# A change to a kernel

A Trainium2 kernel in raw Bass. Each change is traced through the code before it is run; then its result is given, and at the end why.

## The inputs

From the reference program:

~~~python
kernel_name = 'mk_flamingo_gated_d1_seqx_r4_f0c29f'
~~~

The reference program's inputs, by name, type and shape:

~~~text
x: float32 [64, 128, 512]
ctx_2048: float32 [64, 128, 512]
g_xattn: float32 [1]
g_ffn: float32 [1]
L0_xattn_Wh: float32 [4, 128, 128]
L0_xattn_wg_w: float32 [512, 512]
L0_xattn_wo_w: float32 [512, 512]
L0_xattn_gn_gamma: float32 [512]
L0_xattn_gn_beta: float32 [512]
L0_ffn_gate_w: float32 [1408, 512]
L0_ffn_up_w: float32 [1408, 512]
L0_ffn_down_w: float32 [512, 1408]
L0_ffn_gate_s: float32 [1408]
L0_ffn_up_s: float32 [1408]
L0_ffn_down_s: float32 [512]
~~~

## The kernel

This version passes the check below. Parts that the changes do not touch are left out, as marked.

~~~python
import numpy as np
import concourse.bass as bass
from concourse import mybir
from contextlib import ExitStack
B, S, D, H, HD, NI = 64, 128, 512, 4, 128, 11
INTER = NI * 128
NG = B // 4
LATE = B - 4
SEMAPHORES = (
    ["xf", "eye", "whr", "whr2", "wgr", "cols", "rows", "dec", "wor", "wor3", "dld", "outb", "lowld", "vld"]
    + [f"xl{i}" for i in range(4)]
    + [f"{name}{i}" for name in ("ct", "vst", "wst", "wl", "xa", "x1s", "res", "out") for i in range(2)]
    + ["wys", "wyl", "x2s", "x2l"]
    + [f"scr{c}" for c in range(12)] + [f"wld{c}" for c in range(8)]
    + ["ones", "eps", "rs", "rs2", "cthi", "ctlo"]
    + ["G", "tbx", "tbw", "tb2", "z", "v", "w", "lows", "o", "wo", "gm", "um", "dn"]
    + ["tbxh", "tbwh", "tb2h", "Ghi", "whhi", "cthf", "zhi", "wghi", "vev", "wev", "vhi", "wohi", "tg", "si", "hhi"]
    + ["st", "mv", "xn", "tbxe", "tbwe", "tb2e", "Glo", "whlo", "ctlf", "zlo", "wglo", "acc", "and", "low", "lowm"]
    + ["ad", "ahi", "alo", "flag", "vlo", "vlop", "wolo", "y1", "y2", "wy", "wylo", "wyb", "x2b", "x1", "st2", "mv2", "xn2", "ds", "h", "hlo"]
    + ["oe", "of"])
class Program:
    def __init__(self, engine, s):
        self.engine, self.s, self.seen = engine, s, {}
    def wait_ge(self, name, value):
        if self.seen.get(name, 0) < value:
            self.seen[name] = value
            self.engine.wait_ge(self.s[name], value)
def ctl(g, h):
    return 4 * g + h - 1
def first_step(q):
    return 15 * (q - 2) // 4 - 1
def pieces(n):
    return [(q, n - first_step(q)) for q in range(2, B // 2) if 0 <= n - first_step(q) <= 9]
def slot_free(p, n):
    g, j = divmod(n, 15)
    if j < 11:
        p.wait_ge("h", 11 * g + j + 1)
    else:
        p.wait_ge("oe", 4 * g + j - 11 + 1)
def gated_layer(nc, x, ctx_t, wh, wh_t, wg, wo, gate_t, up_t, down_t, cols, rows, decay, eye, out):
    f32, f32r, u32, i32 = mybir.dt.float32, mybir.dt.float32r, mybir.dt.uint32, mybir.dt.int32
    ALU = mybir.AluOpType
    ACT = mybir.ActivationFunctionType
    AX = mybir.AxisListType
    stack = ExitStack()
    with stack:
        def sb(name, shape, dt=f32):
            return stack.enter_context(nc.sbuf_tensor(name, shape, dt))
        def f(ap):
            return ap.bitcast(f32)
        gate = sb("gate", [128, 4, INTER], f32r)
        up = sb("up", [128, 4, INTER], f32r)
        xreg = sb("xreg", [128, NI * 512], f32r)
        wgs = [xreg[:, 2048 * i:2048 * i + 2048].rearrange("p (k n) -> p k n", k=4) for i in range(2)]
        gs_ = [xreg[:, 4096 + 512 * i:4608 + 512 * i].rearrange("p (h n) -> p h n", h=4) for i in range(2)]
        g4 = [xreg[:, 4096 + 512 * i:4608 + 512 * i] for i in range(2)]
        misc = sb("misc", [128, 1216])
        acc = misc[:, 0:512].rearrange("p (h n) -> p h n", h=4)
        stg = misc[:, 512:1216]
        tbuf = misc[:, 0:1024].rearrange("p (t n) -> p t n", t=2)
        turned = [sb(f"turned{i}", [128, 4, 256]) for i in range(2)]
        xbuf = sb("xbuf", [128, 2, 512])
        down = xreg[:, 0:NI * 512].rearrange("p (i n) -> p i n", i=NI)
# ... lines 64 to 66 left out
        def part(kib, n, **dims):
            v = reg[:, 256 * kib:256 * kib + n * int(np.prod(list(dims.values())))]
            names = list(dims)
            return v.rearrange(f"p ({' '.join(names)} n) -> p {' '.join(names)} n", **dims)
        xnt = [[part(16 * b + 8 * i, 512, k=4) for i in range(2)] for b in range(2)]
        whs = part(32, 128, q=2, h=4)
        zt = part(36, 512, q=2, h=4)
        ct = [[part(52 + 16 * b + 8 * i, 512, h=4) for i in range(2)] for b in range(2)]
        def wh_and_z(q, h, b):
            at = 8192 + 512 * q + 128 * h
            apart = 1024 + 1536 * q + 384 * h + 128 * b
            return reg[:, at:at + 2 * apart].rearrange("p (a n) -> p a n", a=2)[:, :, 0:128]
        hid = [part(22 * i, 512, i=NI) for i in range(2)]
        vs_later = [part(52 + 4 * i, 512, b=2) for i in range(2)]
# ... lines 81 to 107 left out
        ps = [stack.enter_context(nc.psum_tensor(f"ps{i}", [128, 4, 2, 128], f32)) for i in range(2)]
        banks = [p[:, 2 * i:2 * i + 2, :, :].rearrange("p a b n -> p (a b n)") for p in ps for i in range(2)]
        po = stack.enter_context(nc.psum_tensor("po", [128, 2, 2, 256], f32))
        ptb = stack.enter_context(nc.psum_tensor("ptb", [128, 4, 128], f32))
        pyb = stack.enter_context(nc.psum_tensor("pyb", [128, 512], f32))
        pz = [po[:, i, :, :].rearrange("p a n -> p (a n)") for i in range(2)]
        v_s = nc.dram_tensor("v_scratch", [128, B, D], f32, kind="Internal").ap()
        w_s = nc.dram_tensor("w_scratch", [128, B, D], f32, kind="Internal").ap()
        gate_s = nc.dram_tensor("gate_scratch", [D, INTER], f32, kind="Internal").ap()
        up_s = nc.dram_tensor("up_scratch", [D, INTER], f32, kind="Internal").ap()
        down_s = nc.dram_tensor("down_scratch", [INTER, D], f32, kind="Internal").ap()
        wy_s = nc.dram_tensor("wy_scratch", [2, 128, D], f32, kind="Internal").ap()
        x2_s = nc.dram_tensor("x2_scratch", [B // 2, 2, 128, D], f32, kind="Internal").ap()
        x1_s = nc.dram_tensor("x1_scratch", [128, B, D], f32, kind="Internal").ap()
# ... lines 122 to 129 left out
        def of_ps(i, half):
            return ps[i][:, 2 * half:2 * half + 2, :, :].rearrange("p a b n -> p (a b) n")
        def bank_x(t):
            return {1: of_ps(1, 0), 2: of_ps(1, 1), 3: pyb[:, :].rearrange("p (k n) -> p k n", k=4)}.get(t, ptb[:, :, :])
        def bank_y(t):
            return of_ps(0, 1) if t in (1, 3) else ptb[:, :, :]
        def xt_to(t, i):
            return xnt[t // 4 % 2][i][:, :, 128 * (t % 4):128 * (t % 4) + 128]
        def x2_to(t, i):
            return x2t[i][:, :, 128 * (t % 4):128 * (t % 4) + 128]
        def pw(t):
            return pyb[:, :] if t < LATE else banks[2 + t % 2]
        def py(t):
            if t in (1, 3):
                return banks[0]
            return ptb[:, :, :].rearrange("p k n -> p (k n)") if t % 2 else pyb[:, :]
        def vs_of(p):
            return vs_first if p == 1 else vs_later
        def wyt_of(t):
            if t in (1, 3):
                return wyt_first
            return [w[:, :, 128 * (t % 2):128 * (t % 2) + 128] for w in wyt]
        def wo_from(k):
            return xr[:, 4 + k, :] if k < 3 else stg[:, 0:512]
        def x2_pair(q, i):
            return x2t[i][:, :, 256 * (q % 2):256 * (q % 2) + 256]
        s = {name: stack.enter_context(nc.semaphore(f"s_{name}")) for name in SEMAPHORES}
        block = stack.enter_context(nc.Block())
        @block.sync
        def _(e):
            p = Program(e, s)
            def x_load(q):
                if q == 3:
                    p.wait_ge("whlo", 1)
                    p.wait_ge("G", 1)
                if q >= 4:
                    p.wait_ge("xn", 2 * q - 6)
                e.dma_start(xr[:, 2 * q % 8:2 * q % 8 + 2, :], x_v[:, 2 * q:2 * q + 2, :]).then_inc(s[f"xl{q % 4}"], 16)
            def ct_load(g, hp):
                if g == 1:
                    p.wait_ge(*(("ctlf", 2) if hp == 0 else ("ctlo", ctl(0, 3))))
                elif g:
                    p.wait_ge("ctlo", ctl(g - 1, 2 * hp + 1))
                e.dma_start(raw[:, 2 * hp:2 * hp + 2, :],
                            ct_v[:, 2 * hp:2 * hp + 2, 512 * g:512 * g + 512]).then_inc(s[f"ct{hp}"], 16)
            def v_store(t):
                p.wait_ge("vev", t + 1)
                e.dma_start(v_s[:, t, :], tmp[:, 2 + t % 2, :]).then_inc(s[f"vst{t % 2}"], 16)
            def w_store(t):
                p.wait_ge("wev", t + 1)
                e.dma_start(w_s[:, t, :], tmp[:, t % 2, :]).then_inc(s[f"wst{t % 2}"], 16)
            def low_load(c, half):
                n = 2 * c + half
                p.wait_ge("low", n)
                at = 1408 * (c - 8) + 704 * half
                e.dma_start(stg[:, :], down_flat[:, at:at + 704]).then_inc(s["lowld"], 16)
            def v_load(q):
                if q >= 4:
                    p.wait_ge("vlop", q - 3)
                elif q:
                    p.wait_ge("vlo", q)
                else:
                    p.wait_ge("ctlo", ctl(NG - 1, 3))
                p.wait_ge("vst0", 16 * (q + 1))
                p.wait_ge("vst1", 16 * (q + 1))
                e.dma_start(raw[:, 0:2, :], v_s[:, 2 * q:2 * q + 2, :]).then_inc(s["vld"], 16)
            def w_load(t):
                if t >= 6:
                    p.wait_ge("wyb", t - 5)
                elif t >= 2:
                    p.wait_ge("tbw", t - 1)
                else:
                    p.wait_ge("ctlo", ctl(NG - 1, 3))
                p.wait_ge(f"wst{t % 2}", 16 * (t // 2 + 1))
                e.dma_start(raw[:, 2 + t % 2, :], w_s[:, t, :]).then_inc(s[f"wl{t % 2}"], 16)
            def x_again(q):
                if q >= 2:
                    p.wait_ge(f"x1s{q % 2}", 16 * (q // 2))
                else:
                    p.wait_ge("xn", 2 * q + 58)
                    if q:
                        p.wait_ge("ad", 1)
                e.dma_start(xr[:, 2 * (q % 2):2 * (q % 2) + 2, :], x_v[:, 2 * q:2 * q + 2, :]).then_inc(s[f"xa{q % 2}"], 16)
            def x1_store(q):
                p.wait_ge("x1", 2 * q + 2)
                e.dma_start(x1_s[:, 2 * q:2 * q + 2, :], xr[:, 2 * (q % 2):2 * (q % 2) + 2, :]).then_inc(s[f"x1s{q % 2}"], 16)
            def residual(q):
                p.wait_ge(f"x1s{q % 2}", 16 * (q // 2 + 1))
                if q >= 2:
                    p.wait_ge(f"out{q % 2}", 16 * (q // 2))
                else:
                    p.wait_ge("wolo", 4)
                    p.wait_ge("alo", 1)
                e.dma_start(xr[:, 4 + 2 * (q % 2):6 + 2 * (q % 2), :], x1_s[:, 2 * q:2 * q + 2, :]).then_inc(s[f"res{q % 2}"], 16)
            def out_store(q):
                p.wait_ge("of", 2 * q + 2)
                e.dma_start(out_v[:, 2 * q:2 * q + 2, :], xr[:, 4 + 2 * (q % 2):6 + 2 * (q % 2), :]).then_inc(s[f"out{q % 2}"], 16)
            def wy_out(q):
                p.wait_ge("wyb", 2 * q - 2)
                if q > 2:
                    p.wait_ge("wyl", 64 * (q - 2))
                e.dma_start(wy_s.rearrange("t p n -> p t n"), tbuf).then_inc(s["wys"], 16)
            def x2_out(q):
                p.wait_ge("x2b", 2 * q - 2)
                e.dma_start(x2_s[q].rearrange("t p n -> p t n"), xbuf[:, :, :]).then_inc(s["x2s"], 16)
            def blocks_in(scratch, dst, name):
                src = scratch.rearrange("t (u r) (c a j) -> a r c (t u) j", u=4, c=4, a=4)
                for a in range(4):
                    to = dst[32 * a:32 * a + 32, :, :].rearrange("r c (x j) -> r c x j", j=32)
                    e.dma_start(to, src[a]).then_inc(s[name], 16)
            def wy_in(q):
                p.wait_ge("wys", 16 * (q - 1))
                if q > 2:
                    p.wait_ge("wylo", q - 2)
                blocks_in(wy_s, turned[0], "wyl")
            def x2_in(q):
                p.wait_ge("x2s", 16 * (q - 1))
                if q > 2:
                    p.wait_ge("tb2e", q + 2)
                blocks_in(x2_s[q], turned[1], "x2l")
            e.dma_start(xr[:, 0, :], x_v[:, 0, :]).then_inc(s["xf"], 16)
            e.dma_start(ident[:, :], eye).then_inc(s["eye"], 16)
            e.dma_start(xr[:, 1, :], x_v[:, 1, :]).then_inc(s["xl0"], 16)
            e.dma_start(xr[:, 6, :].rearrange("p (h n) -> p h n", h=4), wh_t.rearrange("h e d -> e h d")).then_inc(s["whr"], 16)
            x_load(1)
            ct_load(0, 1)
            e.dma_start(xr[:, 7, :].rearrange("p (h n) -> p h n", h=4), wh.rearrange("h d e -> d h e")).then_inc(s["whr2"], 16)
            ct_load(0, 0)
            x_load(2)
            e.dma_start(tmp[:, :, :], wg.rearrange("(k p) n -> p k n", p=128)).then_inc(s["wgr"], 16)
            x_load(3)
            e.dma_start(colsb[:, :], cols).then_inc(s["cols"], 16)
            e.dma_start(rowsb[:, :, :], rows).then_inc(s["rows"], 16)
            for g in range(NG):
                more = g + 1 < NG
                if g == 0:
                    ct_load(1, 0)
                    ct_load(1, 1)
                if g < 12:
                    src, dst, _ = chunks[g]
                    e.dma_start(dst, src).then_inc(s[f"scr{g}"], 16)
                if 1 <= g <= 8:
# ... lines 272 to 275 left out
                if not more:
# ... lines 277 to 281 left out
                    v_store(4 * g + 2)
                    w_load(0)
                    v_load(1)
                    v_store(4 * g + 3)
                    w_load(1)
                    x_again(0)
                    break
# ... lines 289 to 312 left out
                    e.dma_start(stg[:, 0:512], wo_v[:, 3, :]).then_inc(s["wor3"], 16)
            w_store(LATE - 1)
            x_again(1)
            v_load(2)
            w_store(LATE)
            w_store(LATE + 1)
            w_store(LATE + 2)
            w_load(2)
            w_load(3)
            w_load(4)
            w_load(5)
            w_store(LATE + 3)
            v_load(3)
            for c in range(8, 12):
                p.wait_ge(f"scr{c}", 16)
            p.wait_ge("w", B)
            p.wait_ge("v", B)
            p.wait_ge("ad", 1)
            e.dma_start(f(down), down_s.rearrange("(i p) n -> p i n", p=128)).then_inc(s["dld"], 16)
            for g in range(NG):
                for step in range(15):
                    if step == 0 and g:
                        out_store(2 * g - 1)
                    if step == 0 and g == 0:
                        x1_store(0)
                        x1_store(1)
                    if step == 4:
                        residual(2 * g)
                        residual(2 * g + 1)
                    for q, piece in pieces(15 * g + step):
                        if piece == 3:
                            wy_out(q)
                            if q + 1 < B // 2:
                                w_load(2 * q + 2)
                                w_load(2 * q + 3)
                            wy_in(q)
                            if q + 2 < B // 2:
                                v_load(q + 2)
                        if piece == 4:
                            x_again(q)
                        if piece == 9:
                            x2_out(q)
                            x1_store(q)
                    if g + 1 < NG and step in (9, 12):
                        x2_in(2 * g + (2 if step == 9 else 3))
                    if step == 13:
                        out_store(2 * g)
            p.wait_ge("of", B - 1)
            e.dma_start(out_v[:, B - 2, :], xr[:, 6, :]).then_inc(s["outb"], 16)
            p.wait_ge("of", B)
            e.dma_start(out_v[:, B - 1, :], xr[:, 7, :]).then_inc(s["out1"], 16)
            p.wait_ge("out0", 16 * (B // 4))
            p.wait_ge("out1", 16 * (B // 4))
            p.wait_ge("outb", 16)
        @block.scalar
        def _(e):
            p = Program(e, s)
            def xt_hi(t):
                p.wait_ge("tbx", t + 1)
                e.copy(xt_to(t, 0), bank_x(t)).then_inc(s["tbxh"])
            def z_hi(n):
                p.wait_ge("z", n + 1)
                e.copy(zt[:, 0, n % 4, :], pz[n % 2]).then_inc(s["zhi"])
            def ct_first(h):
                p.wait_ge(f"ct{h // 2}", 16)
                e.copy(ct[0][0][:, h, :], raw[:, h, :]).then_inc(s["cthf"])
            def wg_hi(k):
                p.wait_ge("wgr", 16)
                e.copy(wgs[0][:, k, :], tmp[:, k, :]).then_inc(s["wghi"])
            def v_out(t):
                p.wait_ge("v", t + 1)
                if t >= 2:
                    p.wait_ge(f"vst{t % 2}", 16 * (t // 2))
                else:
                    p.wait_ge("wglo", 3 + t)
                e.copy(tmp[:, 2 + t % 2, :].rearrange("p (h n) -> p h n", h=4), ps[t % 2][:, :, 0, :]).then_inc(s["vev"])
            def w_out(t):
                p.wait_ge("w", t + 1)
                if t >= 2:
                    p.wait_ge(f"wst{t % 2}", 16 * (t // 2))
                else:
                    p.wait_ge("wglo", t + 1)
                e.activation(tmp[:, t % 2, :], pw(t), ACT.Relu).then_inc(s["wev"])
            def v_hi(q):
                p.wait_ge("vld", 16 * (q + 1))
                if q == 0:
                    p.wait_ge("v", B - 4)
                elif q == 1:
                    p.wait_ge("w", LATE)
                else:
                    p.wait_ge("o", 1 if q == 2 else q)
                e.copy(vs_of(q)[0], raw[:, 0:2, :]).then_inc(s["vhi"])
            def wo_hi(k):
                p.wait_ge("wor" if k < 3 else "wor3", 16)
                p.wait_ge("v", B - 4)
                e.copy(wos[0][k], wo_from(k)).then_inc(s["wohi"])
            def wy_hi(t):
                p.wait_ge("tbw", t + 1)
                if t == 1:
                    p.wait_ge("w", LATE)
                elif t:
                    p.wait_ge("wo", {2: 1, 3: 2}.get(t, t))
                e.copy(wyt_of(t)[0][:, :, :], bank_y(t)).then_inc(s["tbwh"])
            def x2_hi(t):
                p.wait_ge("tb2", t + 1)
                e.copy(x2_to(t, 0), bank_y(t)).then_inc(s["tb2h"])
            def wy_pair_hi(q):
                p.wait_ge("wyl", 64 * (q - 1))
                p.wait_ge("wo", 2 * q if q > 2 else 3)
                e.copy(wyt[0][:, :, :], turned[0][:, :, :]).then_inc(s["tbwh"])
            def x2_pair_hi(q):
                p.wait_ge("x2l", 64 * (q - 1))
                p.wait_ge("um", 11 * (q // 2))
                e.copy(x2_pair(q, 0), turned[1][:, :, :]).then_inc(s["tb2h"])
            def hidden_hi(m):
                p.wait_ge("h", m + 1)
                e.copy(hid[0][:, m % 11, :], tmp[:, m % 3, :]).then_inc(s["hhi"])
            def silu(g, j):
                m, n = 11 * g + j, 15 * g + j
                p.wait_ge("gm", m + 1)
                if m >= 3:
                    p.wait_ge("hlo", m - 2)
                else:
                    p.wait_ge("wst0", 16 * (B // 2))
                    p.wait_ge("wst1", 16 * (B // 2))
                e.activation(tmp[:, m % 3, :], banks[2 * (n % 2)], ACT.Silu, scale=colsb[:, j:j + 1]).then_inc(s["si"])
# ... lines 439 to 448 left out
            for g in range(NG):
# ... lines 450 to 468 left out
                if not more:
                    v_out(4 * g + 2)
                    v_hi(0)
                    v_out(4 * g + 3)
                    for k in range(4):
                        wo_hi(k)
                    break
                xt_hi(n + 1)
                if g < NG - 2:
                    w_out(4 * g + (0 if g else 1))
                v_out(4 * g + 2)
                xt_hi(n + 2)
                if g:
                    w_out(4 * g + (1 if g < NG - 2 else 0))
                v_out(4 * g + 3)
                xt_hi(n + 3)
                w_out(4 * g + (2 if g < NG - 2 else 1))
            w_out(LATE - 1)
            p.wait_ge("cols", 16)
            e.activation(tg[:, :], colsb[:, 2 * NI:2 * NI + 2], ACT.Tanh).then_inc(s["tg"])
            v_hi(1)
            w_out(LATE)
            w_out(LATE + 1)
            w_out(LATE + 2)
            wy_hi(0)
            wy_hi(1)
            wy_hi(2)
            wy_hi(3)
            v_hi(2)
            x2_hi(0)
            x2_hi(1)
            w_out(LATE + 3)
            x2_hi(2)
            x2_hi(3)
            for g in range(NG):
                for step in range(15):
                    if 1 <= step <= 11:
                        hidden_hi(11 * g + step - 1)
                    for q, piece in pieces(15 * g + step):
                        if piece == 1 and q + 1 < B // 2:
                            v_hi(q + 1)
                        if piece == 6:
                            wy_pair_hi(q)
                    if g + 1 < NG and step in (11, 13):
                        x2_pair_hi(2 * g + (2 if step == 11 else 3))
                    if step < 11:
                        silu(g, step)
        @block.vector
        def _(e):
            p = Program(e, s)
            def stats(t):
                if t:
                    p.wait_ge(f"xl{t // 2 % 4}", 16 * (t // 8 + 1))
                else:
                    p.wait_ge("xf", 16)
                e.bn_stats(st[:, t % 4, :], xr[:, t % 8, :]).then_inc(s["st"])
                p.wait_ge("st", t + 1)
                e.bn_aggr(mv[:, t % 8, :], st[:, t % 4, :]).then_inc(s["mv"])
            def norm(t):
                p.wait_ge("rs", t + 1)
                p.wait_ge("mv", t + 1)
                if t >= 2:
                    p.wait_ge("tbx", t - 1)
                e.tensor_scalar(xn[:, t % 2, :], xr[:, t % 8, :], mv[:, t % 8, 0:1], rs[:, t % 8:t % 8 + 1],
                                ALU.subtract, ALU.mult).then_inc(s["xn"])
            def xt_lo(t):
                p.wait_ge("tbxh", t + 1)
                e.tensor_tensor(xt_to(t, 1), bank_x(t), f(xt_to(t, 0)), ALU.subtract).then_inc(s["tbxe"])
            def z_lo(n):
                p.wait_ge("zhi", n + 1)
                e.tensor_tensor(zt[:, 1, n % 4, :], pz[n % 2], f(zt[:, 0, n % 4, :]), ALU.subtract).then_inc(s["zlo"])
            def ct_first(h):
                p.wait_ge("cthf", h + 1)
                e.tensor_tensor(ct[0][1][:, h, :], raw[:, h, :], f(ct[0][0][:, h, :]), ALU.subtract).then_inc(s["ctlf"])
            def wg_lo(k):
                p.wait_ge("wghi", k + 1)
                e.tensor_tensor(wgs[1][:, k, :], tmp[:, k, :], f(wgs[0][:, k, :]), ALU.subtract).then_inc(s["wglo"])
            def v_acc(t):
                p.wait_ge("vev", t + 1)
                if t:
                    p.wait_ge("acc", t)
                    e.tensor_tensor(acc, acc, ps[t % 2][:, :, 1, :], ALU.add).then_inc(s["acc"])
                else:
                    e.tensor_copy(acc, ps[0][:, :, 1, :]).then_inc(s["acc"])
            def low_bits(c, half):
                n = 2 * c + half
                if c < 8:
                    src = chunks[c][2][:, 704 * half:704 * half + 704].bitcast(u32)
                    p.wait_ge(f"wld{c}", 16)
                else:
                    src = stg[:, :].bitcast(u32)
                    p.wait_ge("lowld", 16 * (n - 15))
                e.tensor_scalar(stg[:, :].bitcast(u32), src, 0xFFF, None, ALU.bitwise_and).then_inc(s["and"])
                p.wait_ge("and", n + 1)
                e.tensor_reduce(low[:, n:n + 1], stg[:, :].bitcast(i32), AX.X, ALU.max).then_inc(s["low"])
            def v_lo(q):
                p.wait_ge("vhi", q + 1)
                e.tensor_tensor(vs_of(q)[1], raw[:, 0:2, :], f(vs_of(q)[0]), ALU.subtract).then_inc(s["vlo"])
            def wo_lo(k):
                p.wait_ge("wohi", k + 1)
                p.wait_ge("v", B)
                e.tensor_tensor(wos[1][k], wo_from(k), f(wos[0][k]), ALU.subtract).then_inc(s["wolo"])
            def halves(ap):
                return ap.rearrange("p (a n) -> p a n", a=2)
            def y_stats(t):
                p.wait_ge("o", t // 2 + 1)
                e.bn_stats(st[:, t % 4, :], po[:, :, t % 2, :]).then_inc(s["st"])
                p.wait_ge("st", B + t + 1)
                e.bn_aggr(mv[:, t % 8, :], st[:, t % 4, :]).then_inc(s["mv"])
            yb_read = [("vst1", 16 * (B // 2))]
            def y_to(t):
                return yb if t < 4 else tbuf[:, t % 2, :]
            def y_scaled(t):
                p.wait_ge("mv", B + t + 1)
                p.wait_ge("rows", 16)
                if t < 4:
                    p.wait_ge(*yb_read[0])
                    yb_read[0] = ("wy", t + 1)
                elif t < 6:
                    p.wait_ge("alo", 1)
                    p.wait_ge("wolo", 4)
                else:
                    p.wait_ge("wys", 16 * (t // 2 - 2))
                e.scalar_tensor_tensor(halves(y_to(t)), po[:, :, t % 2, :], mv[:, t % 8, 0:1], halves(gamma), ALU.subtract,
                                       ALU.mult).then_inc(s["y1"])
            def y_second(t):
                p.wait_ge("y1", t + 1)
                p.wait_ge("rs", B + t + 1)
                e.scalar_tensor_tensor(y_to(t), y_to(t), rs[:, t % 8:t % 8 + 1], beta, ALU.mult, ALU.add).then_inc(s["y2"])
                p.wait_ge("y2", t + 1)
                p.wait_ge(f"wl{t % 2}", 16 * (t // 2 + 1))
                e.tensor_tensor(raw[:, 2 + t % 2, :], raw[:, 2 + t % 2, :], y_to(t), ALU.mult).then_inc(s["wy"])
            def wy_lo(t):
                p.wait_ge("tbwh", t + 1)
                e.tensor_tensor(wyt_of(t)[1][:, :, :], bank_y(t), f(wyt_of(t)[0][:, :, :]), ALU.subtract).then_inc(s["tbwe"])
            def wy_blocks(t):
                p.wait_ge("wy", t + 1)
                e.transpose(tbuf[:, t % 2, :], raw[:, 2 + t % 2, :]).then_inc(s["wyb"])
            def x1(t):
                p.wait_ge("wo", t + 1)
                p.wait_ge(f"xa{t // 2 % 2}", 16 * (t // 4 + 1))
                p.wait_ge("tg", 1)
                e.scalar_tensor_tensor(xr[:, t % 4, :], py(t), tg[:, 0:1], xr[:, t % 4, :], ALU.mult, ALU.add).then_inc(s["x1"])
            def stats2(t):
                p.wait_ge("x1", t + 1)
                e.bn_stats(st2[:, t % 4, :], xr[:, t % 4, :]).then_inc(s["st2"])
                p.wait_ge("st2", t + 1)
                e.bn_aggr(mv2[:, t % 8, :], st2[:, t % 4, :]).then_inc(s["mv2"])
            def norm2(t):
                p.wait_ge("rs2", t + 1)
                p.wait_ge("mv2", t + 1)
                p.wait_ge("x1", t + 1)
                if t >= 6:
                    p.wait_ge("x2b", t - 5)
                elif t >= 2:
                    p.wait_ge("tb2", t - 1)
                e.tensor_scalar(xn[:, t % 2, :], xr[:, t % 4, :], mv2[:, t % 8, 0:1], rs2[:, t % 8:t % 8 + 1],
                                ALU.subtract, ALU.mult).then_inc(s["xn2"])
            def x2_lo(t):
                p.wait_ge("tb2h", t + 1)
                e.tensor_tensor(x2_to(t, 1), bank_y(t), f(x2_to(t, 0)), ALU.subtract).then_inc(s["tb2e"])
            def x2_blocks(t):
                p.wait_ge("xn2", t + 1)
                if t >= 6:
                    p.wait_ge("x2s", 16 * (t // 2 - 2))
                e.transpose(xbuf[:, t % 2, :], xn[:, t % 2, :]).then_inc(s["x2b"])
            def x2_pair_lo(q):
                p.wait_ge("tb2h", q + 3)
                e.tensor_tensor(x2_pair(q, 1), turned[1][:, :, :], f(x2_pair(q, 0)), ALU.subtract).then_inc(s["tb2e"])
            def hidden(g, j):
                m, n = 11 * g + j, 15 * g + j
                p.wait_ge("si", m + 1)
                p.wait_ge("um", m + 1)
                e.scalar_tensor_tensor(tmp[:, m % 3, :], banks[2 * (n % 2) + 1], colsb[:, NI + j:NI + j + 1], tmp[:, m % 3, :],
                                       ALU.mult, ALU.mult).then_inc(s["h"])
            def finish(t):
                g, j = divmod(t, 4)
                p.wait_ge("dn", t + 1)
                p.wait_ge("ds", 1)
                p.wait_ge(*yb_read[0])
                e.tensor_tensor(yb, banks[2 * ((15 * g + 11 + j) % 2)], ds, ALU.mult).then_inc(s["oe"])
                yb_read[0] = ("of", t + 1)
                p.wait_ge("oe", t + 1)
                p.wait_ge(f"res{t // 2 % 2}", 16 * (t // 4 + 1))
                e.tensor_tensor(xr[:, 4 + t % 4, :], xr[:, 4 + t % 4, :], yb, ALU.add).then_inc(s["of"])
# ... lines 654 to 741 left out
            v_lo(1)
            y_stats(0)
            y_stats(1)
            y_scaled(0)
            y_second(0)
            y_scaled(1)
            wo_lo(2)
            wo_lo(3)
            y_second(1)
            wy_lo(0)
            y_stats(2)
            y_stats(3)
            y_scaled(2)
            wy_lo(1)
            y_second(2)
            x1(0)
            y_scaled(3)
            wy_lo(2)
            y_second(3)
            stats2(0)
            x1(1)
            wy_lo(3)
            norm2(0)
            stats2(1)
            x1(2)
            norm2(1)
            stats2(2)
            x2_lo(0)
            x1(3)
            norm2(2)
            stats2(3)
            x2_lo(1)
            norm2(3)
            v_lo(2)
            x2_lo(2)
            x2_lo(3)
            p.wait_ge("rows", 16)
            p.wait_ge("tg", 1)
            e.tensor_scalar(ds, ds, tg[:, 1:2], None, ALU.mult).then_inc(s["ds"])
            y_stats(4)
            y_scaled(4)
            for g in range(NG):
                for step in range(15):
                    if 1 <= step <= 11:
                        hidden(g, step - 1)
                    if step == 0 and g:
                        finish(4 * g - 1)
                    if step >= 12:
                        finish(4 * g + step - 12)
                    for q, piece in pieces(15 * g + step):
                        t = 2 * q
                        if piece == 8:
                            norm2(t)
                            norm2(t + 1)
                            x2_blocks(t)
                            x2_blocks(t + 1)
                        if piece == 2:
                            wy_blocks(t)
                            y_second(t + 1)
                            wy_blocks(t + 1)
                        if piece == 1:
                            y_stats(t + 1)
                            y_scaled(t + 1)
                            y_second(t)
                    for q, piece in pieces(15 * g + step):
                        t = 2 * q
                        if piece == 0:
                            y_stats(t)
                            y_scaled(t)
                        if piece == 7:
                            x1(t)
                            stats2(t)
                            x1(t + 1)
                            stats2(t + 1)
                    if g + 1 < NG and step in (11, 14):
                        x2_pair_lo(2 * g + (2 if step == 11 else 3))
            finish(B - 1)
        @block.gpsimd
        def _(e):
            p = Program(e, s)
            powers = [0]
            def power(dst, var, eps, name):
                e.tensor_scalar(dst, var, eps, None, ALU.add).then_inc(s["eps"])
                powers[0] += 1
                p.wait_ge("eps", powers[0])
                e.tensor_tensor(dst, dst, nhalf[:, :], ALU.pow).then_inc(s[name])
            def rstd(t):
                p.wait_ge("mv", t + 1)
                power(rs[:, t % 8:t % 8 + 1], mv[:, t % 8, 1:2], 1e-5, "rs")
            def y_rstd(t):
                p.wait_ge("mv", B + t + 1)
                power(rs[:, t % 8:t % 8 + 1], mv[:, t % 8, 1:2], 1e-3, "rs")
            def rstd2(t):
                p.wait_ge("mv2", t + 1)
                power(rs2[:, t % 8:t % 8 + 1], mv2[:, t % 8, 1:2], 1e-5, "rs2")
            def ct_split(g, h):
                p.wait_ge(f"ct{h // 2}", 16 * (g + 1))
                if g >= 2:
                    p.wait_ge("v", 4 * g - 4)
                hi, lo = ct[g % 2][0][:, h, :], ct[g % 2][1][:, h, :]
                e.tensor_copy(hi, raw[:, h, :]).then_inc(s["cthi"])
                p.wait_ge("cthi", ctl(g, h))
                e.tensor_tensor(lo, raw[:, h, :], f(hi), ALU.subtract).then_inc(s["ctlo"])
            def v_pair_lo(q):
                p.wait_ge("vhi", q + 1)
                e.tensor_tensor(vs_of(q)[1], raw[:, 0:2, :], f(vs_of(q)[0]), ALU.subtract).then_inc(s["vlop"])
            def wy_pair_lo(q):
                p.wait_ge("tbwh", q + 3)
                e.tensor_tensor(wyt[1][:, :, :], turned[0][:, :, :], f(wyt[0][:, :, :]), ALU.subtract).then_inc(s["wylo"])
            def hidden_lo(m):
                p.wait_ge("hhi", m + 1)
                e.tensor_tensor(hid[1][:, m % 11, :], tmp[:, m % 3, :], f(hid[0][:, m % 11, :]), ALU.subtract).then_inc(s["hlo"])
# ... lines 854 to 858 left out
            rstd(2)
            rstd(3)
            ct_split(0, 2)
            ct_split(0, 3)
            rstd(4)
            for g in range(NG - 1):
                n = 4 * g + 4
                if g == 0:
                    rstd(5)
                ct_split(g + 1, 0)
                if n + 2 < B:
                    rstd(n + 2)
                if n + 3 < B:
                    rstd(n + 3)
                ct_split(g + 1, 1)
                if n + 4 < B:
                    rstd(n + 4)
                ct_split(g + 1, 2)
                if n + 5 < B:
                    rstd(n + 5)
                ct_split(g + 1, 3)
            y_rstd(0)
            y_rstd(1)
            y_rstd(2)
            y_rstd(3)
            rstd2(0)
            rstd2(1)
            rstd2(2)
            rstd2(3)
            y_rstd(4)
            for g in range(NG):
                for step in range(15):
                    if 1 <= step <= 11:
                        hidden_lo(11 * g + step - 1)
                    for q, piece in pieces(15 * g + step):
                        if piece in (0, 1):
                            y_rstd(2 * q + piece)
                        if piece == 2 and q + 1 < B // 2:
                            v_pair_lo(q + 1)
                        if piece == 6:
                            wy_pair_lo(q)
                        if piece == 7:
                            rstd2(2 * q)
                            rstd2(2 * q + 1)
        @block.tensor
        def _(e):
            p = Program(e, s)
            def three(dst, lhs, rhs, k, n):
                for i, (a, b) in enumerate(((0, 0), (0, 1), (1, 0))):
                    last = e.matmul(dst, lhs[a], rhs[b], start=(k == 0 and i == 0), stop=(k == n - 1 and i == 2))
                return last
            def four(bank, src):
                for k in range(4):
                    last = e.transpose(bank[:, k, :], src[:, 128 * k:128 * k + 128], ident[:, :])
                return last
            def xt(t):
                p.wait_ge("xn", t + 1)
                p.wait_ge("eye", 16)
                if t >= 4:
                    p.wait_ge("tbxe", 1 if t == 4 else t)
                four(bank_x(t), xn[:, t % 2, :]).then_inc(s["tbx"])
            def z(n):
                g, h = divmod(n, 4)
                p.wait_ge("tbxe", 4 * g + 4)
                p.wait_ge("Glo", 1)
                if n >= 2:
                    p.wait_ge("zlo", n - 1)
                three(pz[h % 2], [q[:, h, :] for q in gs_], [q[:, h, :] for q in xnt[g % 2]], 0, 1).then_inc(s["z"])
            def v(t, half):
                g, b = divmod(t, 4)
                p.wait_ge("zlo", 4 * g + 2 * half + 2)
                p.wait_ge("ctlo", ctl(g, 3))
# ... lines 931 to 956 left out
            def o(q):
                p.wait_ge(*(("vlo", q + 1) if q < 3 else ("vlop", q - 2)))
                p.wait_ge("alo", 1)
                if q:
                    p.wait_ge("y1", 2 * q)
                for h in range(4):
                    last = three(po[:, h // 2, :, 128 * (h % 2):128 * (h % 2) + 128], [a[:, h, :] for a in a_parts],
                                 [b[:, :, 128 * h:128 * h + 128] for b in vs_of(q)], 0, 1)
                last.then_inc(s["o"])
            def wy_t(t):
                p.wait_ge("wy", t + 1)
                if t == 0:
                    p.wait_ge("tbxe", B)
                if t == 1:
                    p.wait_ge("vev", B)
                    p.wait_ge("acc", B)
                if t in (2, 3):
                    p.wait_ge("tbwe", t - 1)
                four(bank_y(t), raw[:, 2 + t % 2, :]).then_inc(s["tbw"])
            def x2_t(t):
                p.wait_ge("xn2", t + 1)
                if t < 2:
                    p.wait_ge("tbwe", t + 3)
                else:
                    p.wait_ge("tb2e", t - 1)
                four(bank_y(t), xn[:, t % 2, :]).then_inc(s["tb2"])
            def wo_mm(t, ks):
                if 0 in ks:
                    p.wait_ge(*(("tbwe", t + 1) if t < 4 else ("wylo", t // 2 - 1)))
                    p.wait_ge("wolo", 4)
                    p.wait_ge(*{0: ("wev", LATE), 1: ("vev", B), 4: ("x1", 3), 5: ("tb2e", 4)}.get(t, ("x1", t - 1)))
                for k in ks:
                    last = three(py(t), [q[:, k, :] for q in wyt_of(t)], [q[k] for q in wos], k, 4)
                if 3 in ks:
                    last.then_inc(s["wo"])
            def product(exact, dst, lhs, rhs, k, n, left):
                act, wt = (rhs, lhs) if left else (lhs, rhs)
                pairs = [(wt, act[0]), (wt, act[1])] if exact else [(f(wt), f(act[0])), (wt, act[1])]
                for i, (a, b) in enumerate(pairs):
                    l, r = (a, b) if left else (b, a)
                    last = e.matmul(dst, l, r, start=(k == 0 and i == 0), stop=(k == n - 1 and i == 1))
                return last
            def up_mm(exact, g, j):
                n = 15 * g + j
# ... lines 1001 to 1003 left out
                        for c in range(8):
                            p.wait_ge(f"wld{c}", 16)
                        p.wait_ge("wev", B)
                        p.wait_ge("acc", B)
                        p.wait_ge("flag", 1)
                if n >= 2:
                    slot_free(p, n - 2)
                for which, (wt, name) in enumerate(((gate, "gm"), (up, "um"))):
                    for k in range(4):
                        last = product(exact, banks[2 * (n % 2) + which], wt[:, k, 128 * j:128 * j + 128],
                                       [x2t[0][:, k, :], x2t[1][:, k, :]], k, 4, True)
                    last.then_inc(s[name])
            def down_mm(exact, g, t):
                n = 15 * g + 11 + t
                sl = slice(128 * t, 128 * t + 128)
                slot_free(p, n - 2)
                p.wait_ge("hlo", 11 * g + 10)
                if g == 0:
                    p.wait_ge("dld", 16)
                for i in range(NI):
                    if i == NI - 1:
                        p.wait_ge("hlo", 11 * g + 11)
                    last = product(exact, banks[2 * (n % 2)], [hid[0][:, i, sl], hid[1][:, i, sl]], down[:, i, :], i, NI, False)
                last.then_inc(s["dn"])
            def ffn(exact):
                for g in range(NG):
                    for step in range(15):
                        for q, piece in pieces(15 * g + step):
                            if piece == 0:
                                o(q)
                            if piece == 7:
                                wo_mm(2 * q, range(4))
                                wo_mm(2 * q + 1, range(4))
                        if step < 11:
                            up_mm(exact, g, step)
                        else:
                            down_mm(exact, g, step - 11)
            xt(0)
            p.wait_ge("whr", 16)
            wt = xr[:, 6, :].rearrange("p (h n) -> p h n", h=4)
            for h in range(4):
                last = e.matmul(pz[0][:, 128 * h:128 * h + 128], wt[:, h, :], wt[:, h, :], start=True, stop=True)
            last.then_inc(s["G"])
            xt(1)
            xt(2)
            xt(3)
            for g in range(NG):
                n, more = 4 * g + 4, g + 1 < NG
                z(4 * g)
                z(4 * g + 1)
                if g:
                    w(4 * g - (1 if more else 2))
                    z(4 * g + 2)
                    z(4 * g + 3)
                else:
                    z(2)
                    z(3)
                    w(0)
                if more:
                    xt(n)
                v(4 * g, 0)
# ... lines 1065 to 1121 left out
def decay_t():
    gam = np.float32(1.0) - np.float32(2.0) ** (-5.0 - np.arange(H, dtype=np.float32))
    idx = np.arange(S, dtype=np.float32)
    expo = idx[None, :] - idx[:, None]
    m = np.where(expo[None] <= 0, gam[:, None, None].astype(np.float64) ** np.minimum(expo, 0)[None], 0.0)
    m = m / np.sqrt(m.sum(axis=-1))[:, None, :] / np.sqrt(float(HD))
    return np.ascontiguousarray(m.transpose(2, 0, 1).reshape(S, H * S).astype(np.float32))
def kernel(x, ctx_2048, g_xattn, g_ffn, L0_xattn_Wh, L0_xattn_wg_w, L0_xattn_wo_w, L0_xattn_gn_gamma, L0_xattn_gn_beta,
           L0_ffn_gate_w, L0_ffn_up_w, L0_ffn_down_w, L0_ffn_gate_s, L0_ffn_up_s, L0_ffn_down_s):
# ... lines 1131 to 1134 left out
    def laid(a):
        return _np.ascontiguousarray(a)
    c = {k: _np.asarray(v) for k, v in dict(
        x=x, ctx=ctx_2048, gx=g_xattn, gf=g_ffn, wh=L0_xattn_Wh, wg=L0_xattn_wg_w, wo=L0_xattn_wo_w,
# ... lines 1139 to 1158 left out
    args = [nc.dram_tensor(n, a.shape, _mybir.dt.from_np(a.dtype), kind="ExternalInput").ap() for n, a in arrays.items()]
    args.append(nc.dram_tensor("out", (B, S, D), _mybir.dt.float32, kind="ExternalOutput").ap())
    gated_layer(nc, *args)
    r = _run(nc, [arrays], core_ids=[0])
    return r.results[0]["out"]
~~~

## The check

Each version is built for the chip and then run in the instruction-level simulator with its race detector on. The run must end, and the outputs must be finite and agree with the reference within bounds. A version can fail by a data race, a semaphore race, a deadlock, NaN or inf, wrong values, a read of memory that it has not written, or a refusal by the build. The simulator fills memory that was never written with NaN and refuses most reads of bytes that still belong to an earlier tile.

## Change 1, to the kernel above

~~~diff
--- before.py
+++ after.py
@@ -10,7 +10,7 @@
     ["xf", "eye", "whr", "whr2", "wgr", "cols", "rows", "dec", "wor", "wor3", "dld", "outb", "lowld", "vld"]
     + [f"xl{i}" for i in range(4)]
     + [f"{name}{i}" for name in ("ct", "vst", "wst", "wl", "xa", "x1s", "res", "out") for i in range(2)]
-    + ["wys", "wyl", "x2s", "x2l"]
+    + ["wys0", "wys1", "wyl", "x2s", "x2l"]
     + [f"scr{c}" for c in range(12)] + [f"wld{c}" for c in range(8)]
     + ["ones", "eps", "rs", "rs2", "cthi", "ctlo"]
     + ["G", "tbx", "tbw", "tb2", "z", "v", "w", "lows", "o", "wo", "gm", "um", "dn"]
@@ -28,9 +28,9 @@
 def ctl(g, h):
     return 4 * g + h - 1
 def first_step(q):
-    return 15 * (q - 2) // 4 - 1
+    return 15 * (q - 3) // 4 + 1 if q > 2 else -2
 def pieces(n):
-    return [(q, n - first_step(q)) for q in range(2, B // 2) if 0 <= n - first_step(q) <= 9]
+    return [(q, n - first_step(q)) for q in range(2, B // 2) if 0 <= n - first_step(q) <= 12]
 def slot_free(p, n):
     g, j = divmod(n, 15)
     if j < 11:
@@ -224,11 +224,11 @@
             def out_store(q):
                 p.wait_ge("of", 2 * q + 2)
                 e.dma_start(out_v[:, 2 * q:2 * q + 2, :], xr[:, 4 + 2 * (q % 2):6 + 2 * (q % 2), :]).then_inc(s[f"out{q % 2}"], 16)
-            def wy_out(q):
-                p.wait_ge("wyb", 2 * q - 2)
-                if q > 2:
-                    p.wait_ge("wyl", 64 * (q - 2))
-                e.dma_start(wy_s.rearrange("t p n -> p t n"), tbuf).then_inc(s["wys"], 16)
+            def wy_out(t):
+                p.wait_ge("wyb", t - 3)
+                if t >= 6:
+                    p.wait_ge("wyl", 64 * (t // 2 - 2))
+                e.dma_start(wy_s[t % 2], tbuf[:, t % 2, :]).then_inc(s[f"wys{t % 2}"], 16)
             def x2_out(q):
                 p.wait_ge("x2b", 2 * q - 2)
                 e.dma_start(x2_s[q].rearrange("t p n -> p t n"), xbuf[:, :, :]).then_inc(s["x2s"], 16)
@@ -238,7 +238,8 @@
                     to = dst[32 * a:32 * a + 32, :, :].rearrange("r c (x j) -> r c x j", j=32)
                     e.dma_start(to, src[a]).then_inc(s[name], 16)
             def wy_in(q):
-                p.wait_ge("wys", 16 * (q - 1))
+                p.wait_ge("wys0", 16 * (q - 1))
+                p.wait_ge("wys1", 16 * (q - 1))
                 if q > 2:
                     p.wait_ge("wylo", q - 2)
                 blocks_in(wy_s, turned[0], "wyl")
@@ -340,21 +341,26 @@
                         residual(2 * g)
                         residual(2 * g + 1)
                     for q, piece in pieces(15 * g + step):
+                        if piece == 12:
+                            x2_out(q)
+                            x1_store(q)
                         if piece == 3:
-                            wy_out(q)
+                            wy_out(2 * q)
                             if q + 1 < B // 2:
                                 w_load(2 * q + 2)
-                                w_load(2 * q + 3)
-                            wy_in(q)
                             if q + 2 < B // 2:
                                 v_load(q + 2)
                         if piece == 4:
+                            wy_out(2 * q + 1)
+                            if q + 1 < B // 2:
+                                w_load(2 * q + 3)
+                            wy_in(q)
+                        if piece == 6:
                             x_again(q)
-                        if piece == 9:
-                            x2_out(q)
-                            x1_store(q)
-                    if g + 1 < NG and step in (9, 12):
-                        x2_in(2 * g + (2 if step == 9 else 3))
+                    if g + 1 < NG and step == 9:
+                        x2_in(2 * g + 2)
+                    if g + 1 < NG and step == (12 if g else 14):
+                        x2_in(2 * g + 3)
                     if step == 13:
                         out_store(2 * g)
             p.wait_ge("of", B - 1)
@@ -500,19 +506,22 @@
             w_out(LATE + 3)
             x2_hi(2)
             x2_hi(3)
+            v_hi(3)
             for g in range(NG):
                 for step in range(15):
                     if 1 <= step <= 11:
                         hidden_hi(11 * g + step - 1)
+                    if step < 11:
+                        silu(g, step)
                     for q, piece in pieces(15 * g + step):
                         if piece == 1 and q + 1 < B // 2:
                             v_hi(q + 1)
                         if piece == 6:
                             wy_pair_hi(q)
-                    if g + 1 < NG and step in (11, 13):
-                        x2_pair_hi(2 * g + (2 if step == 11 else 3))
-                    if step < 11:
-                        silu(g, step)
+                    if g + 1 < NG and step == 11:
+                        x2_pair_hi(2 * g + 2)
+                    if g + 1 < NG and step == (13 if g else 14):
+                        x2_pair_hi(2 * g + 3)
         @block.vector
         def _(e):
             p = Program(e, s)
@@ -588,7 +597,7 @@
                     p.wait_ge("alo", 1)
                     p.wait_ge("wolo", 4)
                 else:
-                    p.wait_ge("wys", 16 * (t // 2 - 2))
+                    p.wait_ge(f"wys{t % 2}", 16 * (t // 2 - 2))
                 e.scalar_tensor_tensor(halves(y_to(t)), po[:, :, t % 2, :], mv[:, t % 8, 0:1], halves(gamma), ALU.subtract,
                                        ALU.mult).then_inc(s["y1"])
             def y_second(t):
@@ -780,6 +789,8 @@
             e.tensor_scalar(ds, ds, tg[:, 1:2], None, ALU.mult).then_inc(s["ds"])
             y_stats(4)
             y_scaled(4)
+            y_stats(5)
+            y_scaled(5)
             for g in range(NG):
                 for step in range(15):
                     if 1 <= step <= 11:
@@ -790,25 +801,23 @@
                         finish(4 * g + step - 12)
                     for q, piece in pieces(15 * g + step):
                         t = 2 * q
-                        if piece == 8:
+                        if piece == 11:
+                            x2_blocks(t + 1)
+                        if piece == 10:
                             norm2(t)
                             norm2(t + 1)
                             x2_blocks(t)
-                            x2_blocks(t + 1)
-                        if piece == 2:
-                            wy_blocks(t)
-                            y_second(t + 1)
-                            wy_blocks(t + 1)
-                        if piece == 1:
-                            y_stats(t + 1)
-                            y_scaled(t + 1)
-                            y_second(t)
+                        if piece in (2, 3):
+                            y_second(t + piece - 2)
+                            wy_blocks(t + piece - 2)
                     for q, piece in pieces(15 * g + step):
                         t = 2 * q
-                        if piece == 0:
-                            y_stats(t)
-                            y_scaled(t)
-                        if piece == 7:
+                        if piece in (0, 1):
+                            y_stats(t + piece)
+                            y_scaled(t + piece)
+                    for q, piece in pieces(15 * g + step):
+                        t = 2 * q
+                        if piece == 9:
                             x1(t)
                             stats2(t)
                             x1(t + 1)
@@ -886,6 +895,7 @@
             rstd2(2)
             rstd2(3)
             y_rstd(4)
+            y_rstd(5)
             for g in range(NG):
                 for step in range(15):
                     if 1 <= step <= 11:
@@ -895,9 +905,9 @@
                             y_rstd(2 * q + piece)
                         if piece == 2 and q + 1 < B // 2:
                             v_pair_lo(q + 1)
-                        if piece == 6:
+                        if piece == 7:
                             wy_pair_lo(q)
-                        if piece == 7:
+                        if piece == 9:
                             rstd2(2 * q)
                             rstd2(2 * q + 1)
         @block.tensor
@@ -1031,7 +1041,7 @@
                         for q, piece in pieces(15 * g + step):
                             if piece == 0:
                                 o(q)
-                            if piece == 7:
+                            if piece == 9:
                                 wo_mm(2 * q, range(4))
                                 wo_mm(2 * q + 1, range(4))
                         if step < 11:
~~~

### Trace

1. Hunks in diff order.
 - `SEMAPHORES`: `wys` becomes `wys0`, `wys1`.
 - `first_step`: `15 * (q - 3) // 4 + 1 if q > 2 else -2`; `pieces` now spans 0..12.
 - `wy_out(t)`: one half of `tbuf` to `wy_s[t % 2]`, on its own semaphore. `wy_in` waits on both.
 - Sync loop: `x2_out`/`x1_store` go to piece 12, `wy_out` is split over pieces 3 and 4, `x_again` goes to 6. `x2_in(2g+2)` stays at step 9; `x2_in(2g+3)` is at 12, or 14 for g = 0.
 - Scalar: `v_hi(3)` hoisted, `silu` before the pieces, `x2_pair_hi` at 11 and 13/14.
 - Vector: `y_scaled` waits on `wys{t%2}`; `y_stats(5)`, `y_scaled(5)` hoisted; pieces 2, 3, 9, 10, 11 rearranged.
 - Pool: `y_rstd(5)` hoisted, `wy_pair_lo` at 7, `rstd2` at 9. Tensor: `wo_mm` at 9.

2. Start steps. q=2: -2; q=3: 1; q=4: 15//4+1 = 4; q=5: 30//4+1 = 8; q=6: 45//4+1 = 12; q=7: 16; q=31: 105+1 = 106, so its piece 12 is at 118, inside the 240 steps. No piece is cut off at the end. Gaps between successive q are 3 or 4.

3. Which pieces of q=2 are lost at the front? At n=0 it is at piece 2, so pieces 0 and 1 never run. Piece 0 was already lost before (start -1), with `y_stats(4)`, `y_scaled(4)`, `y_rstd(4)` as prologue; the matching tensor prologue is left out. Piece 1 carried `v_hi(3)`, `y_stats(5)`, `y_scaled(5)`, `y_rstd(5)`; each is now in a prologue. `y_second(4)` has moved to piece 2, n=0. Nothing is missing.

4. Does the hoisted `v_hi(3)` block? It waits `vld` 64 and `o` 3. `v_load(3)` is on sync before its loop, and `o(2)` is the tensor prologue that `y_stats(4)` also needs. It closes. `y_scaled(5)` writes `misc[:, 512:1024]`, over `stg`; its waits `alo` 1 and `wolo` 4 follow the last read of `stg` in `wo_lo(3)`.

5. The split store. `wy_blocks(4)` brings `wyb` to 1, and `wy_out(4)` waits t-3 = 1; `wy_out(5)` waits 2. `y_scaled(6)` at n=1 waits `wys0` 16, given by `wy_out(4)` on sync at n=1, which needs `wy_blocks(4)` at vector n=0. `y_scaled(7)` at n=2 waits `wys1` 16 from `wy_out(5)`, sync n=2, which needs `wy_blocks(5)` at vector n=1. A middle trip, t=10 at n=8: `wys0` 48 needs `wy_out(8)`, sync n=7. Each semaphore has one store outstanding per half, since `wy_out(6)` first waits `wyl` 64, and `wy_in(2)` had waited for both counts. No mixed increments meet a wait.

6. Reuse of `turned[0]`. `wy_in(3)` at sync n=5 waits `wylo` 1, from `wy_pair_lo(2)` at pool n=5, whose `tbwh` 5 comes from scalar n=4. `wy_in(4)` at n=8 waits `wylo` 2, pool n=8; `hidden_lo(7)` in front of it needs only `hidden(7)` and `hidden_hi(7)`, neither of which waits on sync n=8. No cycle there.

7. Does placing `silu` first trap scalar? `wy_pair_hi(3)` at n=7 waits `wo` 6, from `wo_mm(5)` at tensor n=7, ahead of `up_mm(7)`, which `silu(7)` needs. The order agrees.

8. `xr` reuse. `x_again(4)` at sync n=10 waits `x1s0` 32; `x1_store(2)` is piece 12 of q=2, n=10, listed before q=4. `x_again(5)` at 14 follows `x1_store(3)` at 13. `x2_out(q)` stands ahead of `x1_store(q)` and waits `x2b` 2q-2, so `norm2` has read the rows. This holds provided sync reaches n=10.

9. Does sync reach n=10? In the loop the pieces of a step come first, then `if g + 1 < NG and step == 9: x2_in(2 * g + 2)`. At g=0, step 9, this is `x2_in(2)`, and its first line is `p.wait_ge("x2s", 16 * (q - 1))`, that is 16. The only printed increment of `x2s` is in `x2_out`, called only under `if piece == 12`. For q=2, piece 12 is n = 12 + (-2) = 10. At n=9 q=2 is at piece 11, q=3 at 8, q=4 at 5 and q=5 at 1: none issues `x2_out`.

10. Could another path supply those 16? The printed `x2_out` counts `x2b` from t=4 (`2 * q - 2` = 2 for q=2), so q=2 is the first store; q=0 and 1 go through the `x2_t` transposes instead. Vector finishes `x2_blocks(5)` at piece 11, n=9, so its data is ready, but the DMA that would raise `x2s` sits behind the wait on the same sync program. The Trainium overview says each engine has its own instruction stream and program counter, so that wait must pass before the next sync instruction issues. `Program.seen` does not skip it either: `x2s` has no earlier recorded value on sync. Under the old numbers q=2 stored at piece 9, n=8, before step 9; the new numbers put the store two steps later and leave this load at 9.

11. The neighbouring load. `x2_in(3)` for g=0 is at step 14, after `x2_out(3)` at n=13. For g=1, `x2_in(4)` at n=24 follows `x2_out(4)` at 16 and `x2_in(5)` at n=27 follows `x2_out(5)` at 20. Only the first trip is out of order.

12. What follows from the stall. Sync never issues `x2_out(2)`, `x1_store(2)` or `x_again(4)`; scalar at step 11 waits `x2l` 64 in `x2_pair_hi(2)`, and vector waits in `x1(8)` at n=13 on `xa0`. All engines stop and no output beyond the first stores appears.

13. Weighing. The left-out parts of kernel and `up_mm` do not bear on this wait. The self-wait on sync at n=9 is certain on every schedule, and no earlier race came out of steps 3 to 8. The forecast is a hang.

Verdict before the run: it deadlocks (chance of passing: 3 in 100).

### Result

The version deadlocked.

~~~text
DeadlockException: Deadlock detected!
simulate(): machine quiescent with 53 timeline(s) still parked — deadlock:
  core 0 I-11568: parked on SemWait { wait: SyncWait { sync_type: semaphore, id: 228, ant_name: Some("s_oe"), wait_mode: sem_ge_imm, wait_value: Some(1), wait_reg: None }, receive_overhead_ns: 29 }
  core 0 I-11585: pa
~~~

## Trying a fix

Steps 9 and 10 of the trace found it: `x2_in(2)` waits for `x2s` 16 before `x2_out(2)`. The message's `oe` 1 is downstream: `down_mm` at n=13 needs `finish(0)`, but vector stops at n=11 in `x2_pair_lo(2)`. The message is cut after `I-11585`.

~~~diff
--- before.py
+++ after.py
@@ -358,5 +358,5 @@
                         if piece == 6:
                             x_again(q)
-                    if g + 1 < NG and step == 9:
+                    if g + 1 < NG and step == (9 if g else 10):
                         x2_in(2 * g + 2)
                     if g + 1 < NG and step == (12 if g else 14):
~~~

At n=10 the pieces issue `x2_out(2)` first, whose `x2b` 2 comes from vector n=9; `x2_in(2)` then supplies `x2l` 64 for scalar step 11. Later groups keep step 9, already behind their stores. `x2_in(3)` at 14 follows `x2_out(3)` at 13 and `tb2e` 5 at vector n=11. A fault hidden behind the stall or in left-out lines remains possible, but the recounted printed waits and reuses close. Chance of passing: 88 in 100.

The patched version passed the check.

The run confirms that placing `x2_in(2)` behind `x2_out(2)` cures the deadlock; it is no proof for a chip, where the patched version was not run. One correction: "vector stops at n=11 in `x2_pair_lo(2)`" is false. `x2_blocks(6)` stands before it in that step and waits `x2s` 16. The patch gives up one step between the first load and `x2_pair_hi(2)`, and sync waits right behind the store.

## Why change 1 failed

Each engine runs its own program in order, so a wait cannot be met by a DMA listed after it in the same program. In the earlier passing kernel `x2_out(2)` came at piece 9, step 8, before the load at step 9.

A chip would hang too: the unsatisfiable wait is in the program, and the debugging page of the Trainium skill names such waits as a cause of hangs.

The trace in hindsight. Step 9 decided it, with step 10 ruling out another source of `x2s`. Step 12 is false in one place and misleading in another. "vector waits in `x1(8)` at n=13 on `xa0`": vector stops earlier, at step 11, in `x2_blocks(6)` (q = 3, piece 10), so `finish(0)` at step 12 was not reached. "no output beyond the first stores appears" suggests that some output is stored: `out_store(0)` stands at step 13, so no store to `out` is issued at all. Step 4's placing of `o(2)` in the tensor prologue rests on left-out lines. The pass of the patched version bears out, in the simulator, the order and race checks of steps 4 to 8 as far as that version shares those lines.

To carry over. When a software pipeline's offsets are shifted, compute the absolute step of each producer and of each consumer scheduled at a fixed step, for the first trip in particular. If a store is moved behind a wait for that same store in one engine's program, the engine stops at the wait and never issues the store.
